# Block-local attention, then a top-2 mixture-of-experts layer with shared expert

A Trainium2 kernel in raw Bass, and a series of changes to it. Each change is traced through the code, then its result is given.

The kernel is written per engine, with semaphores as the only order between engines. Phase 1 walks 16 groups of 512 tokens through attention, a norm and the router, and scatters rows to per-expert queues while the expert weights are split into high and low parts. Phase 2 walks 135 tiles of 128 queued rows: the tensor engine computes both hidden products, `h_T` transposes the result into `bank[3]`, the scalar engine's `hidden_hi` and the vector engine's `hidden_lo` make `h_hi`, `h_lo` and `h_b`, and `tile_out` multiplies them by the output weights. The first four tiles and the last three are unrolled, and the others run four to a loop trip. Phase 3 adds the shared expert and the gathered expert rows, and normalizes.

## The inputs

The reference program's inputs, by name, type and shape:

~~~text
L0_attn_x: float32 [16, 512, 256]
L0_attn_Wq: float32 [256, 256]
L0_attn_bq: float32 [256]
L0_attn_Wk: float32 [256, 256]
L0_attn_bk: float32 [256]
L0_attn_Wv: float32 [256, 256]
L0_attn_bv: float32 [256]
L0_ffn_router_DE: float32 [256, 8]
L0_ffn_w_in_shared_FD: float32 [512, 256]
L0_ffn_w_out_shared_DF: float32 [256, 512]
L0_ffn_w_swiglu_FD: float32 [512, 256]
L0_ffn_w_in_eDF: float32 [8, 256, 512]
L0_ffn_w_swiglu_eDF: float32 [8, 256, 512]
L0_ffn_w_out_eFD: float32 [8, 512, 256]
~~~

## The kernel

This version passes the check below. Parts that the changes do not touch are left out, as marked.

~~~python
from contextlib import ExitStack
import concourse.bass as bass
from concourse import mybir
from concourse.bass import IndirectOffsetOnAxis, ds
ALU = mybir.AluOpType
ACT = mybir.ActivationFunctionType
AX = mybir.AxisListType
F32 = mybir.dt.float32
F32R = mybir.dt.float32r
BF16 = mybir.dt.bfloat16
I32 = mybir.dt.int32
U32 = mybir.dt.uint32
P = 128
D = 256
DC = D // P
F = 512
FC = F // P
HALF = 3 * F
E = 8
TOP_K = 2
TOKENS = 16 * 512
BLOCK = 32
HALVES = 2 * E
NT = 4
GROUP = NT * P
GROUPS = TOKENS // GROUP
TILES = (TOP_K * TOKENS + E * (P - 1)) // P
QBLOCKS = TOKENS // P + 1
QROWS = QBLOCKS * P
ROW = D + E
RING = 4
TAIL = (TILES - 1) // RING * RING
EPS = 1e-5
OFF_BLOCK = -1e30
BIG = 3e38
RSQRT_MAGIC = 0x5F3759DF
NEWTON = 3
def at_least(eng, sem, n):
    if not isinstance(n, int) or n > 0:
        eng.wait_ge(sem, n)
def build(nc, x, wqT, wkT, wvT, bq, bk, bv, router, w_in_shT, w_sw_shT, w_out_shT, w_in, w_sw, w_out,
          ident, mask, tri, experts, out):
    with ExitStack() as ctx:
        ends = {}
        def sb(name, shape, dt=F32):
            a = ctx.enter_context(nc.sbuf_tensor(name, shape, dt))
            ends[name] = nc.sbuf_base
            return a
        def over(name, owner, shape, last, dt=F32R):
            size = 4
            for n in shape[1:]:
                size *= n
            return nc.alloc_sbuf_tensor_at(name, shape, dtype=dt, offset=ends[owner] - 4 * last - size)
        def sem(name):
            return ctx.enter_context(nc.semaphore(name))
        bank = [ctx.enter_context(nc.psum_tensor(f"bank{i}", [P, 512], F32)) for i in range(8)]
# ... lines 57 to 127 left out
        def flat(a):
            return a.rearrange("p a b -> p (a b)")
        def f32(a):
            return a.bitcast(F32)
# ... lines 132 to 145 left out
        queues = nc.dram_tensor("queues", [E * QROWS + P, ROW], F32, kind="Internal").ap()
        x1_dram = nc.dram_tensor("x1_dram", [TOKENS, D], F32, kind="Internal").ap()
        y_dram = nc.dram_tensor("y_dram", [TILES * P, D], F32, kind="Internal").ap()
# ... lines 149 to 275 left out
        def wait_apart(eng, sem_, n):
            n = n if isinstance(n, int) else eng.snap(n)
            eng.wait_ge(ident_in, 16)
            at_least(eng, sem_, n)
        def groups(eng, body, ahead):
            for g in range(ahead):
                body(g, g % 2)
            pairs = (GROUPS - ahead) // 2
            with eng.Fori(0, pairs) as i:
                for u in range(2):
                    body(i * 2 + (ahead + u), (ahead + u) % 2)
            for g in range(ahead + 2 * pairs, GROUPS):
                body(g, g % 2)
        def stages(eng, stage):
            stage(0, 0, 0, True)
            stage(1, 1, 1, True)
            with eng.Fori(0, (GROUPS - 4) // 2) as i:
                for u in range(2):
                    stage(i * 2 + (2 + u), u, 2, True)
            stage(GROUPS - 2, 0, 2, True)
            stage(GROUPS - 1, 1, 2, False)
        @block.sync
        def _(sp):
# ... lines 299 to 311 left out
            def phase1(g, par):
                if not (isinstance(g, int) and g < 2):
                    store_x1(g - 2, par)
                if not (isinstance(g, int) and g == 0):
                    if not (isinstance(g, int) and g + 1 == GROUPS):
                        sp.wait_ge(y_ok, g)
                        sp.dma_start(x_sb[1 - par], x_g[g + 1] if isinstance(g, int) else x_g[ds(g + 1, 1)].rearrange("a p t d -> p (a t) d"))\
                          .then_inc(x_in[1 - par], 16)
                    load_half(g - 1, w_raw)
            def load_half(g, raw):
                at_least(sp, w_lo_ok, g)
                for i, src in enumerate((wi_g, ws_g)):
                    sp.dma_start(raw[:, i * F:(i + 1) * F], src[:, ds(g, 1), :].rearrange("p a f -> p (a f)")).then_inc(expert_in, 16)
                sp.dma_start(raw[:, 2 * F:3 * F].rearrange("p (c d) -> p c d", d=D),
                             wo_g[:, ds(g, 1), :, :].rearrange("p a c d -> p (a c) d")).then_inc(expert_in, 16)
            def store_x1(g, par):
                sp.wait_ge(x1_act, g + 1)
                sp.wait_ge(x1_dve, g + 1)
                dst = x1_g[g] if isinstance(g, int) else x1_g[ds(g, 1)].rearrange("a p t d -> p (a t) d")
                sp.dma_start(dst, x1row[par][:, :, 0:D]).then_inc(x1_stored[par], 16)
            sp.wait_ge(qkv_lo_ok, 3)
            phase1(0, 0)
# ... lines 334 to 346 left out
            for e in range(E):
                end = sp.value_load(end_i[0:1, e:e + 1], min_val=e * QROWS, max_val=e * QROWS + TOKENS)
                sp.dma_start(queues[ds(end, P), :], zero_row[:, :]).then_inc(padded, 16)
            for s in range(2):
                sp.wait_ge(scattered[s], 16 * TOP_K * NT * GROUPS // 2)
# ... lines 352 to 356 left out
            def load_xs(t, r):
                if not (isinstance(t, int) and t < RING):
                    sp.wait_ge(xsT_ps, t - RING + 1)
                    sp.wait_ge(gate_ok, t - RING + 1)
                b = sp.value_load(tile_bi[0:1, ds(t, 1)], min_val=0, max_val=E * QBLOCKS)
                sp.dma_start(xs[r], queues[ds(b * P, P), :]).then_inc(xs_in[r], 16)
            def store_y(t, r):
                sp.wait_ge(y2_ok, t + 1)
                sp.dma_start(y_dram[ds(t * P, P), :], y2[r]).then_inc(y_stored[r], 16)
            for t in range(RING):
                load_xs(t, t)
# ... lines 368 to 376 left out
            def z_load(g, par):
                if not isinstance(g, int) or g >= 2:
                    sp.wait_ge(z1T_ps, g - 1)
                    sp.wait_ge(za_ok, g - 1)
                src = x1_g[g] if isinstance(g, int) else x1_g[ds(g, 1)].rearrange("a p t d -> p (a t) d")
                sp.dma_start(z1[par], src).then_inc(z1_in[par], 16)
            def z_store(g):
                sp.wait_ge(o_ok, g + 1)
                dst = out_g[g] if isinstance(g, int) else out_g[ds(g, 1)].rearrange("a p t d -> p (a t) d")
                sp.dma_start(dst, o_sb[:, :, :]).then_inc(o_stored, 16)
            def phase3(g, par):
                z_load(g, par)
                if not isinstance(g, int) or g >= 2:
                    z_store(g - 2)
# ... lines 391 to 404 left out
        def _(pool):
# ... lines 406 to 409 left out
            def scatter(g, par):
                wait_apart(pool, gates_ok, g + 1)
                for k in range(TOP_K):
                    for t in range(NT):
                        pool.indirect_dma_start(
                            out=queues, out_offset=IndirectOffsetOnAxis(ap=slot_i[:, par, k, t:t + 1], axis=0),
                            in_=x1row[par][:, t, :], in_offset=None).then_inc(scattered[par], 16)
            def split_expert(g, raw=w_raw):
                pool.wait_ge(w_hi_ok, g + 1)
                pool.tensor_tensor(w_lo[:, ds(g, 1), :].rearrange("p a n -> p (a n)"), raw[:, :],
                                   f32(w_hi[:, ds(g, 1), :].rearrange("p a n -> p (a n)")), ALU.subtract).then_inc(w_lo_ok, 1)
            def add_bias(g, par):
                pool.wait_ge(xT_ps, g * DC + DC)
                pool.tensor_tensor(x_sb[par], x_sb[par], bv_sb[:, :].unsqueeze(1).to_broadcast([P, NT, D]),
                                   ALU.add).then_inc(x_bias_ok, 1)
            def phase1(g, par):
                add_bias(g, par)
                if not (isinstance(g, int) and g < 2):
                    split_expert(g - 2)
                    scatter(g - 2, par)
# ... lines 430 to 435 left out
            n = 0
            for m, src in enumerate((w_in_shT, w_sw_shT, w_out_shT)):
                k = src.shape[0] // P
                for half in range(2):
                    c = slice(half * k // 2, (half + 1) * k // 2)
                    rows = shared_raw.rearrange("p (k n) -> p k n", k=k // 2)
                    if n > 0:
                        pool.wait_ge(shared_lo_ok, n)
                    pool.dma_start(rows,
                                   src.rearrange("(h k p) n -> h p k n", h=2, p=P)[half]).then_inc(shared_in, 16)
                    n += 1
                    pool.wait_ge(shared_in, 16 * n)
                    pool.tensor_copy(shared_hi[m][:, c, :], rows).then_inc(shared_hi_ok, 1)
                    pool.wait_ge(shared_hi_ok, n)
                    pool.tensor_tensor(shared_lo[m][:, c, :], rows, f32(shared_hi[m][:, c, :]), ALU.subtract).then_inc(shared_lo_ok, 1)
            for r in range(RING):
                pool.wait_ge(y_stored[r], 16 * len(range(r, TILES, RING)))
            def gather(g, par):
                pool.wait_ge(zc_ok, g + 1)
                pool.tensor_copy(group_slots[par][:, :], yslot_i[:, ds(g * (TOP_K * NT), TOP_K * NT)]).then_inc(slots_here, 1)
                wait_apart(pool, slots_here, g + 1)
                for j in range(TOP_K * NT):
                    ix = group_slots[par][:, j:j + 1]
                    pool.indirect_dma_start(
                        out=yg[par][:, j, :], out_offset=None, in_=y_dram,
                        in_offset=IndirectOffsetOnAxis(ap=ix, axis=0)).then_inc(gathered[par], 16)
            def pair(g, par):
                if isinstance(g, int):
                    pool.wait_ge(gathered[par], 16 * TOP_K * NT * (g // 2 + 1))
                else:
                    pool.wait_ge(gathered[par], (g - par) * (8 * TOP_K * NT) + 16 * TOP_K * NT)
                pool.tensor_tensor(yg[par][:, 0:NT, :], yg[par][:, 0:NT, :], yg[par][:, NT:2 * NT, :], ALU.add).then_inc(pair_ok, 1)
            def gather_and_pair(g, par):
                gather(g, par)
                if not (isinstance(g, int) and g == 0):
                    pair(g - 1, 1 - par)
# ... lines 472 to 474 left out
        def _(pe):
            def chunk_transposes(rows, dst, k):
                for t in range(NT):
                    mm = pe.transpose(dst[:, t * P:(t + 1) * P], rows[:, t, k * P:(k + 1) * P], ident_sb[:, :])
                return mm
            def project(w, dst, c, sig, w_ready):
                if w_ready:
                    pe.wait_ge(qkv_lo_ok, w + 1)
                for n, (wp, rows) in enumerate(((w_qkv_hi, xT_hi), (w_qkv_lo, xT_hi), (w_qkv_hi, xT_lo))):
                    for k in range(DC):
                        mm = pe.matmul(dst[:, :], wp[:, w * DC + k, c * P:(c + 1) * P], rows[:, k, :],
                                       start=(n == 0 and k == 0), stop=(n == 2 and k == DC - 1))
                mm.then_inc(sig, 1)
            def probs_T(g):
                pe.wait_ge(p_ok, g + 1)
                for t in range(NT):
                    mm = pe.transpose(bank[2][:, t * P:(t + 1) * P], p_sb[:, t, :], ident_sb[:, :])
                mm.then_inc(pT_ps, 1)
            def probs_v(g):
                pe.wait_ge(pT_ok, g + 1)
                pe.wait_ge(v_ok, g + 1)
                for t in range(NT):
                    mm = pe.matmul(bank[5 + t // 2][:, (t % 2) * D:(t % 2 + 1) * D], pT[:, t, :], v_sb[:, t, :],
                                   start=True, stop=True)
                    if t % 2:
                        mm.then_inc(pv_ps, 1)
            def x1_T(g, par):
                pe.wait_ge(x1_act, g + 1)
                pe.wait_ge(x1_dve, g + 1)
                for k in range(DC):
                    mm = chunk_transposes(x1row[par], bank[5 + k], k)
                mm.then_inc(x1T_ps, 1)
            def logits(g):
                pe.wait_ge(x1T_act, g + 1)
                pe.wait_ge(x1T_dve, g + 1)
                for t in range(NT):
                    for k in range(DC):
                        mm = pe.matmul(bank[7][:, t * E:(t + 1) * E], x1T[:, k, t * P:(t + 1) * P], router_sb[:, k, :],
                                       start=(k == 0), stop=(k == DC - 1))
                mm.then_inc(logit_ps, 1)
            def ranks(g):
                pe.wait_ge(chosen_ok, g + 1)
                ch = chosen[:, :, :].rearrange("p t e -> p (t e)")
                rk = bank[7][:, 64:64 + NT * E]
                pe.matmul(rk, trib[:, 0, :], ch, start=True, stop=False, skip_group_check=True)
                for s in range(1, NT):
                    pe.matmul(bank[7][:, 64 + s * E:64 + NT * E], trib[:, 1, :], ch[:, 0:(NT - s) * E],
                              start=False, stop=(s == NT - 1), skip_group_check=True)
                for t in range(NT):
                    mm = pe.matmul(bank[7][:, 128:128 + E], trib[:, 1, :], ch[:, t * E:(t + 1) * E],
                                   start=(t == 0), stop=(t == NT - 1), skip_group_check=True)
                mm.then_inc(rank_ps, 1)
            def stage(g, par, prev, more):
# ... lines 528 to 532 left out
                pe.wait_ge(x_lo_ok, g + 1)
                at_least(pe, v_ok, g)
                project(0, bank[3], 0, q_ps, not prev)
                if prev:
# ... lines 537 to 547 left out
                for t in range(NT):
                    for n, (rows, w) in enumerate(((xT_hi, w_qkv_hi), (xT_hi, w_qkv_lo), (xT_lo, w_qkv_hi))):
                        for k in range(DC):
                            mm = pe.matmul(bank[3 + t // 2][:, (t % 2) * D:(t % 2 + 1) * D], rows[:, k, t * P:(t + 1) * P],
                                           w[:, 2 * DC + k, :], start=(n == 0 and k == 0), stop=(n == 2 and k == DC - 1))
                mm.then_inc(v_ps, 1)
                pe.wait_ge(k_ok, g + 1)
                at_least(pe, pT_ok, g)
                for t in range(NT):
                    for k in range(DC):
                        c = slice(t * P, (t + 1) * P)
                        mm = pe.matmul(bank[2][:, c], qT[:, k, c], kT[:, k, c], start=(k == 0), stop=(k == DC - 1))
                mm.then_inc(s_ps, 1)
                if more:
                    x_T(g + 1, 1 - par, 0)
                if prev:
                    x1_T(g - 1, 1 - par)
                if more:
                    x_T(g + 1, 1 - par, 1)
            def x_T(g, par, k):
                pe.wait_ge(x_in[par], (g - par) * 8 + 16)
                chunk_transposes(x_sb[par], bank[k], k).then_inc(xT_ps, 1)
            pe.wait_ge(ident_in, 16)
            x_T(0, 0, 0)
            x_T(0, 0, 1)
            stages(pe, stage)
            last = GROUPS - 1
            logits(last - 1)
            probs_T(last)
            probs_v(last)
            ranks(last - 1)
            x1_T(last, last % 2)
            logits(last)
            ranks(last)
            pe.wait_ge(count_ok, GROUPS)
            pe.wait_ge(place_ok, GROUPS)
            pe.wait_ge(w_lo_ok, GROUPS)
            pe.wait_ge(tables_ok, 1)
            def xs_T(t, r):
                pe.wait_ge(xs_in[r], 16 * (t // RING + 1) if isinstance(t, int) else (t - r) * (16 // RING) + 16)
                at_least(pe, xs_lo_ok, t)
                for k in range(DC):
                    mm = pe.transpose(bank[0][:, k * P:(k + 1) * P], xs[r][:, k * P:(k + 1) * P], ident_sb[:, :])
                mm.then_inc(xsT_ps, 1)
            def hidden(t, r, first, dst, e, sig, free):
                at_least(pe, free, t)
                for n, (rows, w) in enumerate(((xs_hi, w_hi), (xs_lo, w_hi), (xs_b, w_lo))):
                    for k in range(DC):
                        mm = pe.matmul(dst[:, :], rows[r % 2][:, k, :],
                                       w[:, ds(e * 2 + k, 1), first:first + F].rearrange("p a f -> p (a f)"),
                                       start=(n == 0 and k == 0), stop=(n == 2 and k == DC - 1))
                mm.then_inc(sig, 1)
            def h_T(t):
                pe.wait_ge(h_ok, t + 1)
                at_least(pe, h_lo_ok, t)
                for c in range(FC):
                    mm = pe.transpose(bank[3][:, c * P:(c + 1) * P], h2[:, c * P:(c + 1) * P], ident_sb[:, :])
                mm.then_inc(hT_ps, 1)
            def tile_out(t, r, e):
                pe.wait_ge(h_hi_ok, t + 1)
                if not isinstance(t, int) or t >= 2:
                    pe.wait_ge(y2_ok, t - 1)
                for n, (rows, w) in enumerate(((h_hi, w_hi), (h_lo, w_hi), (h_b, w_lo))):
                    if n > 0:
                        pe.wait_ge((h_lo_ok, h_b_ok)[n - 1], t + 1)
                    for c in range(FC):
                        first = 2 * F + (c % 2) * D
                        mm = pe.matmul(bank[4 + r % 2][:, 0:D], rows[:, c, :],
                                       w[:, ds(e * 2 + c // 2, 1), first:first + D].rearrange("p a f -> p (a f)"),
                                       start=(n == 0 and c == 0), stop=(n == 2 and c == FC - 1))
                mm.then_inc(y_ps, 1)
            def experts_of(t):
                both = pe.value_load(tile_ei[0:1, ds(t, 1)], min_val=0, max_val=E * E - 1)
                return ((both >> (E.bit_length() - 1)).with_bounds(min_val=0, max_val=E - 1),
                        (both & (E - 1)).with_bounds(min_val=0, max_val=E - 1))
            def tile(t, r, e, e_prev, prev, ahead):
                if prev:
                    h_T(t - 1)
                if e is None:
                    e_prev, e = experts_of(t)
                hidden(t, r, F, bank[2], e, sw_ps, h_ok)
                e_next = experts_of(t + 1)[1] if ahead > 0 else None
                if prev:
                    tile_out(t - 1, (r - 1) % RING, e_prev)
                if ahead > 1:
                    xs_T(t + 2, (r + 2) % RING)
                if ahead > 0:
                    hidden_in(t + 1, (r + 1) % RING, e_next)
                return e, e_next
            def hidden_in(t, r, e):
                pe.wait_ge(xs_lo_ok, t + 1)
                hidden(t, r, 0, bank[1], e, mid_ps, act_ok)
            def tiles(first, n, prev, left):
                e = e_prev = None
                for r in range(n):
                    e_prev, e = tile(first + r, r, e, e_prev, prev or r > 0, left + n - 1 - r)
            xs_T(0, 0)
            xs_T(1, 1)
            hidden_in(0, 0, experts_of(0)[1])
            tiles(0, RING, False, 2)
            with pe.Fori(1, TAIL // RING) as i:
                tiles(i * RING, RING, True, 2)
            tiles(TAIL, TILES - TAIL, True, 0)
            h_T(TILES - 1)
            tile_out(TILES - 1, (TILES - 1) % RING, experts_of(TILES - 1)[1])
            def z1_T(g, par):
                pe.wait_ge(z1_in[par], (g - par) * 8 + 16)
                at_least(pe, z1_lo_ok, g)
                for k in range(DC):
                    mm = chunk_transposes(z1[par], bank[k], k)
                mm.then_inc(z1T_ps, 1)
            def shared_out(g):
                at_least(pe, za_ok, g)
                for half in range(2):
                    for c in range(FC):
                        if half == 0:
                            pe.wait_ge(h3_lo_ok, g * FC + (c + 1))
                        for t in (half, 2 + half):
                            for n, (rows, w) in enumerate(((h3_hi, shared_hi), (h3_hi, shared_lo), (h3_lo, shared_hi))):
                                mm = pe.matmul(bank[6 + t // 2][:, half * D:(half + 1) * D], rows[:, c, t * P:(t + 1) * P],
                                               w[2][:, c, :], start=(c == 0 and n == 0), stop=(c == FC - 1 and n == 2))
                mm.then_inc(o_ps, 1)
            def shared_hidden(g):
                pe.wait_ge(z1_lo_ok, g + 1)
                for c in range(FC):
                    for m, b, sig, free in ((0, 2, mid3_ps, act3_ok), (1, 4, sw3_ps, h3_ok)):
                        if not isinstance(g, int) or g * FC + c >= 2:
                            pe.wait_ge(free, g * FC + (c - 1))
                        for n, (w, rows) in enumerate(((shared_hi, z1_hi), (shared_lo, z1_hi), (shared_hi, z1_lo))):
                            for k in range(DC):
                                mm = pe.matmul(bank[b + c % 2][:, :], w[m][:, k, c * P:(c + 1) * P], rows[:, k, :],
                                               start=(n == 0 and k == 0), stop=(n == 2 and k == DC - 1))
                        mm.then_inc(sig, 1)
            def phase3(g, par):
                z1_T(g, par)
                if isinstance(g, int) and g == 0:
                    pe.wait_ge(y2_ok, TILES)
                    pe.wait_ge(shared_lo_ok, 6)
                if not (isinstance(g, int) and g == 0):
                    shared_out(g - 1)
                shared_hidden(g)
# ... lines 689 to 691 left out
        def _(act):
            def probs(g):
                act.wait_ge(s_ok, g + 1)
                at_least(act, pT_ps, g)
                at_least(act, rinv_ok, g)
                for t in range(NT):
                    a = act.activation(p_sb[:, t, :], s_sb[:, t, :], ACT.Exp, bias=nmax[:, t:t + 1], scale=-1.0,
                                       accum_out=rsum[:, t:t + 1])
                a.then_inc(p_ok, 1)
            def probs_T(g):
                act.wait_ge(pT_ps, g + 1)
                at_least(act, pv_ps, g * 2)
                act.activation(pT[:, :, :].rearrange("p t k -> p (t k)"), bank[2][:, :], ACT.Copy).then_inc(pT_ok, 1)
            def x1_T(g):
                act.wait_ge(x1T_ps, g + 1)
                act.activation(x1T[:, 0, :], bank[5][:, :], ACT.Copy).then_inc(x1T_act, 1)
            def gate_exp(g):
                act.wait_ge(logit_ok, g + 1)
                at_least(act, en1_ok, g)
                act.activation(en[:, :, :], logit[:, :, :], ACT.Exp, scale=-1.0).then_inc(en_ok, 1)
            def split_expert(g, raw=w_raw):
                act.wait_ge(expert_in, g * 48 + 48)
                act.activation(w_hi[:, ds(g, 1), :].rearrange("p a n -> p (a n)"), raw[:, :], ACT.Copy).then_inc(w_hi_ok, 1)
            def norm_apply1(g, par):
                act.wait_ge(shift_ok[0], g + 1)
                for t in range(NT // 2):
                    a = act.activation(x1row[par][:, t, 0:D], x1row[par][:, t, 0:D], ACT.Identity,
                                       bias=shift[:, t:t + 1], scale=rs[:, t:t + 1])
                a.then_inc(x1_act, 1)
            def x_hi(g, k):
                act.wait_ge(xT_ps, g * DC + (k + 1))
                act.activation(xT_hi[:, k, :], bank[k][:, :], ACT.Copy).then_inc(x_hi_ok, 1)
            def stage(g, par, prev, more):
                if prev:
# ... lines 726 to 741 left out
                for c in range(2):
                    a = act.activation(v_sb[:, 2 * c:2 * c + 2, :].rearrange("p t e -> p (t e)"), bank[3 + c][:, :], ACT.Copy)
                a.then_inc(v_ok, 1)
                if prev:
                    norm_apply1(g - 1, 1 - par)
                if more:
                    x_hi(g + 1, 0)
                if prev:
                    x1_T(g - 1)
                if more:
                    x_hi(g + 1, 1)
            for i in range(3):
                c = slice(i * DC * D, (i + 1) * DC * D)
                act.wait_ge(attn_in[i], 16)
                act.activation(flat(w_qkv_hi[:, :, :])[:, c], w_raw[:, c], ACT.Copy).then_inc(qkv_hi_ok, 1)
            x_hi(0, 0)
            x_hi(0, 1)
            act.wait_ge(const_in, 16 * 7)
            stages(act, stage)
            last = GROUPS - 1
            probs(last)
            probs_T(last)
            gate_exp(last - 1)
            split_expert(last - 1)
            norm_apply1(last, 1)
            x1_T(last)
            gate_exp(last)
            split_expert(last, w_raw_last)
            def rows_hi(t, r):
                act.wait_ge(xsT_ps, t + 1)
                act.activation(xs_hi[r % 2][:, :, :].rearrange("p k c -> p (k c)"), bank[0][:, 0:D], ACT.Copy).then_inc(xs_hi_ok, 1)
            def silu(t, r):
                act.wait_ge(mid_ps, t + 1)
                act.wait_ge(gate_ok, t + 1)
                at_least(act, h_ok, t)
                act.activation(act2, bank[1][:, :], ACT.Silu, scale=gate[r % 2][:, 0:1]).then_inc(act_ok, 1)
            def hidden_hi(t, r):
                act.wait_ge(hT_ps, t + 1)
                act.activation(h_hi[:, :, :].rearrange("p c k -> p (c k)"), bank[3][:, :], ACT.Copy).then_inc(h_hi_ok, 1)
            def copy_out(t, r):
                act.wait_ge(y_ps, t + 1)
                if not isinstance(t, int) or t >= RING:
                    act.wait_ge(y_stored[r], (t - r) * (16 // RING))
                act.activation(y2[r], bank[4 + r % 2][:, 0:D], ACT.Copy).then_inc(y2_ok, 1)
            def tile(t, r, prev, ahead):
                if ahead:
                    rows_hi(t + 1, (r + 1) % RING)
                silu(t, r)
                if prev:
                    hidden_hi(t - 1, (r - 1) % RING)
                    copy_out(t - 1, (r - 1) % RING)
            rows_hi(0, 0)
            for t in range(RING):
                tile(t, t, t > 0, True)
            with act.Fori(1, TAIL // RING) as i:
                for r in range(RING):
                    tile(i * RING + r, r, True, True)
            for t in range(TAIL, TILES):
                tile(t, t % RING, True, t < TILES - 1)
            hidden_hi(TILES - 1, (TILES - 1) % RING)
            copy_out(TILES - 1, (TILES - 1) % RING)
            def shared_act(g):
                act.wait_ge(z1T_ps, g + 1)
                for k in range(DC):
                    a = act.activation(z1_hi[:, k, :], bank[k][:, :], ACT.Copy)
                a.then_inc(z1_hi_ok, 1)
                if not (isinstance(g, int) and g < 2):
                    norm_apply(g - 2)
                for c in range(FC):
                    act.wait_ge(mid3_ps, g * FC + (c + 1))
                    if not isinstance(g, int) or g * FC + c >= 2:
                        act.wait_ge(h3_ok, g * FC + (c - 1))
                    act.activation(act3[c % 2], bank[2 + c % 2][:, :], ACT.Silu).then_inc(act3_ok, 1)
                    if c > 0:
                        shared_h_hi(g, c - 1)
                shared_h_hi(g, FC - 1)
            def shared_h_hi(g, c):
                act.wait_ge(h3_ok, g * FC + (c + 1))
                act.activation(h3_hi[:, c, :], h3[c % 2], ACT.Copy).then_inc(h3_hi_ok, 1)
            def norm_apply(g):
                act.wait_ge(shift_ok[1], g + 1)
                at_least(act, o_stored, g * 16)
                for t in range(NT):
                    a = act.activation(o_sb[:, t, :], z_sb[:, t, :], ACT.Identity, bias=shift[:, t:t + 1], scale=rs[:, t:t + 1])
                a.then_inc(o_ok, 1)
# ... lines 827 to 833 left out
        def _(dve):
            def x_lo(g):
                for k in range(DC):
                    dve.wait_ge(x_hi_ok, g * DC + (k + 1))
                    i = dve.tensor_tensor(xT_lo[:, k, :], bank[k][:, :], f32(xT_hi[:, k, :]), ALU.subtract)
                i.then_inc(x_lo_ok, 1)
# ... lines 840 to 848 left out
            def norm_stats(which, n, src):
                for t in range(NT):
                    i = dve.bn_stats(stats[:, t, :], src[:, t, :])
                i.then_inc(stats_ok[which], 1)
                wait_apart(dve, stats_ok[which], n)
                for t in range(NT):
                    i = dve.bn_aggr(mv[:, t, :], stats[:, t, :])
                i.then_inc(mv_ok[which], 1)
# ... lines 857 to 896 left out
            def x1_T(g):
                dve.wait_ge(x1T_ps, g + 1)
                dve.tensor_copy(x1T[:, 1, :], bank[6][:, :]).then_inc(x1T_dve, 1)
            def choose(g, par):
                dve.wait_ge(logit_ps, g + 1)
                at_least(dve, en_ok, g)
                dve.tensor_copy(logit[:, :, :].rearrange("p t e -> p (t e)"), bank[7][:, 0:NT * E]).then_inc(logit_ok, 1)
                wait_apart(dve, logit_ok, g + 1)
# ... lines 905 to 913 left out
                dve.wait_ge(topf_ok, g + 1)
                sel_g = sel[:, ds(g, 1), :, :].rearrange("p a j e -> p (a j) e")
                dve.tensor_tensor(sel_g,
                                  exp_sb[:, 0, :].unsqueeze(1).to_broadcast([P, TOP_K * NT, E]),
                                  topf[:, :, :].rearrange("p k t -> p (k t)").unsqueeze(2).to_broadcast([P, TOP_K * NT, E]),
                                  ALU.is_equal).then_inc(sel_ok, 1)
                dve.wait_ge(sel_ok, g + 1)
                at_least(dve, rank_ps, g)
                dve.tensor_tensor(chosen[:, :, :], sel_g[:, 0:NT, :], sel_g[:, NT:2 * NT, :], ALU.add).then_inc(chosen_ok, 1)
            def gates(g, par):
                dve.wait_ge(en_ok, g + 1)
                dve.tensor_scalar(en[:, :, :], en[:, :, :], 1.0, None, ALU.add).then_inc(en1_ok, 1)
                dve.wait_ge(en1_ok, g + 1)
                dve.reciprocal(x1row[par][:, :, D:ROW], en[:, :, :]).then_inc(gates_ok, 1)
            def place_rows(g, par):
                dve.wait_ge(rank_ps, g + 1)
                at_least(dve, place2_ok, g)
                dve.tensor_tensor(place[:, :, :], bank[7][:, 64:64 + NT * E].rearrange("p (t e) -> p t e", t=NT),
                                  count[:, :].unsqueeze(1).to_broadcast([P, NT, E]), ALU.add).then_inc(place_ok, 1)
                dve.wait_ge(place_ok, g + 1)
                dve.tensor_tensor(count[:, :], bank[7][:, 128:128 + E], count[:, :], ALU.add).then_inc(count_ok, 1)
                sel_g = sel[:, ds(g, 1), :, :].rearrange("p a j e -> p (a j) e")
                for k in range(TOP_K):
                    i = dve.tensor_tensor(place2[:, k, :, :], sel_g[:, k * NT:(k + 1) * NT, :], place[:, :, :], ALU.mult)
                i.then_inc(place2_ok, 1)
                dve.wait_ge(place2_ok, g + 1)
                slot_g = slot_f[:, ds(g, 1), :].rearrange("p a j -> p (a j)")
                dve.tensor_reduce(slot_g, place2[:, :, :, :].rearrange("p k t e -> p (k t) e"), AX.X, ALU.add)\
                   .then_inc(slotf_ok, 1)
# ... lines 943 to 946 left out
            def scores(g):
                wait_apart(dve, s_ps, g + 1)
                at_least(dve, pT_ps, g)
                for t in range(NT):
                    i = dve.tensor_tensor_reduce(s_sb[:, t, :], bank[2][:, t * P:(t + 1) * P], mask_sb[:, :], -1.0, BIG,
                                                 ALU.add, ALU.min, nmax[:, t:t + 1])
                i.then_inc(s_ok, 1)
# ... lines 954 to 985 left out
            def step(i):
                steps[0] += 1
                i.then_inc(t_step, 1)
                dve.wait_ge(t_step, steps[0])
# ... lines 990 to 1011 left out
                                   ends.unsqueeze(1).to_broadcast([P, TILES, E]), ALU.is_ge))
            step(dve.tensor_reduce(tile_e, past[0:1, :, 1:E + 1], AX.X, ALU.add))
            step(dve.tensor_scalar(tile_e, tile_e, float(E - 1), None, ALU.min))
            step(dve.tensor_copy(tile_ei[:, 0:1], tile_e[:, 0:1]))
            step(dve.scalar_tensor_tensor(out=tile_ei[:, 1:TILES], in0=tile_e[:, 0:TILES - 1], scalar=float(E),
                                          in1=tile_e[:, 1:TILES], op0=ALU.mult, op1=ALU.add))
            step(dve.tensor_scalar(hop[:, :], hop[:, :], -1.0, float(QBLOCKS), ALU.mult, ALU.add))
            step(dve.tensor_tensor(walk[0:1, :, :], past[0:1, :, 1:E + 1],
                                   hop[0:1, :].unsqueeze(1).to_broadcast([1, TILES, E]), ALU.mult))
            step(dve.tensor_reduce(tile_b, walk[0:1, :, :], AX.X, ALU.add))
            step(dve.tensor_tensor(tile_b, tile_b, tile_no[0:1, :], ALU.add))
            dve.tensor_scalar(tile_bi, tile_b, float(E * QBLOCKS), None, ALU.min).then_inc(tables_ok, 1)
            step(dve.tensor_tensor(onehot, past[:, :, 0:E], past[:, :, 1:E + 1], ALU.subtract))
            step(dve.tensor_tensor(ysel[:, :, :], sel[:, :, :, :].rearrange("p g j e -> p (g j) e"),
                                   base_d[:, :].unsqueeze(1).to_broadcast([P, GROUPS * TOP_K * NT, E]), ALU.mult))
            yslot = s_sb[:, 0, :]
            step(dve.tensor_reduce(yslot, ysel[:, :, :], AX.X, ALU.add))
            dve.tensor_tensor(yslot_i, yslot,
                              slot_f[:, :, :].rearrange("p g j -> p (g j)"), ALU.add).then_inc(yslot_ok, 1)
            def gate_of(t, r):
                dve.wait_ge(xs_in[r], 16 * (t // RING + 1) if isinstance(t, int) else (t - r) * (16 // RING) + 16)
                at_least(dve, gate_ok, t)
                dve.tensor_tensor(gate_j[:, :], xs[r][:, D:ROW], onehot[:, ds(t, 1), :].rearrange("p a e -> p (a e)"),
                                  ALU.mult).then_inc(gatej_ok, 1)
                dve.wait_ge(gatej_ok, t + 1)
                dve.tensor_reduce(gate[r % 2][:, 0:1], gate_j[:, :], AX.X, ALU.add).then_inc(gate_ok, 1)
            def rows_lo(t, r):
                dve.wait_ge(xs_hi_ok, t + 1)
                dve.tensor_tensor(xs_lo[r % 2][:, :, :].rearrange("p k c -> p (k c)"), bank[0][:, 0:D],
                                  f32(xs_hi[r % 2][:, :, :].rearrange("p k c -> p (k c)")), ALU.subtract)
                dve.tensor_copy(xs_b[r % 2][:, :, :].rearrange("p k c -> p (k c)"),
                                f32(xs_hi[r % 2][:, :, :].rearrange("p k c -> p (k c)"))).then_inc(xs_lo_ok, 1)
            def hidden_lo(t, r):
                dve.wait_ge(h_hi_ok, t + 1)
                dve.tensor_tensor(h_lo[:, :, :].rearrange("p c k -> p (c k)"), bank[3][:, :],
                                  f32(h_hi[:, :, :].rearrange("p c k -> p (c k)")), ALU.subtract).then_inc(h_lo_ok, 1)
                dve.tensor_copy(h_b.rearrange("p c k -> p (c k)"),
                                f32(h_hi[:, :, :].rearrange("p c k -> p (c k)"))).then_inc(h_b_ok, 1)
            def product(t, r):
                dve.wait_ge(act_ok, t + 1)
                dve.wait_ge(sw_ps, t + 1)
                dve.wait_ge(gate_ok, t + 1)
                at_least(dve, hT_ps, t)
                dve.scalar_tensor_tensor(out=h2, in0=bank[2][:, :], scalar=gate[r % 2][:, 0:1],
                                         in1=act2, op0=ALU.mult, op1=ALU.mult).then_inc(h_ok, 1)
            def tile(t, r, prev, ahead):
                if ahead:
                    gate_of(t + 1, (r + 1) % RING)
                    rows_lo(t + 1, (r + 1) % RING)
                if prev:
                    hidden_lo(t - 1, (r - 1) % RING)
                product(t, r)
            gate_of(0, 0)
            rows_lo(0, 0)
            for t in range(RING):
                tile(t, t, t > 0, True)
            with dve.Fori(1, TAIL // RING) as i:
                for r in range(RING):
                    tile(i * RING + r, r, True, True)
            for t in range(TAIL, TILES):
                tile(t, t % RING, True, t < TILES - 1)
            hidden_lo(TILES - 1, (TILES - 1) % RING)
            def add_shared(g, par):
                dve.wait_ge(o_ps, g + 1)
                dve.wait_ge(z1_in[par], (g - par) * 8 + 16)
                at_least(dve, o_ok, g)
                for c in range(2):
                    i = dve.tensor_tensor(z_sb[:, 2 * c:2 * c + 2, :], bank[6 + c][:, :].rearrange("p (t d) -> p t d", t=2),
                                          z1[par][:, 2 * c:2 * c + 2, :], ALU.add)
                i.then_inc(za_ok, 1)
            def add_experts(g, par):
                dve.wait_ge(za_ok, g + 1)
                dve.wait_ge(pair_ok, g + 1)
                dve.tensor_tensor(z_sb[:, :, :], z_sb[:, :, :], yg[par][:, 0:NT, :], ALU.add).then_inc(zc_ok, 1)
            def stats_of_sum(g):
                dve.wait_ge(zc_ok, g + 3)
                norm_stats(1, g + 1, z_sb)
            def z1_lo_of(g):
                dve.wait_ge(z1_hi_ok, g + 1)
                for k in range(DC):
                    i = dve.tensor_tensor(z1_lo[:, k, :], bank[k][:, :], f32(z1_hi[:, k, :]), ALU.subtract)
                i.then_inc(z1_lo_ok, 1)
            def shared_product(g, c):
                dve.wait_ge(act3_ok, g * FC + (c + 1))
                dve.wait_ge(sw3_ps, g * FC + (c + 1))
                if not isinstance(g, int) or g * FC + c >= 2:
                    dve.wait_ge(h3_lo_ok, g * FC + (c - 1))
                dve.tensor_tensor(h3[c % 2], bank[4 + c % 2][:, :], act3[c % 2], ALU.mult).then_inc(h3_ok, 1)
            def shared_lo_of(g, c):
                dve.wait_ge(h3_hi_ok, g * FC + (c + 1))
                dve.tensor_tensor(h3_lo[:, c, :], h3[c % 2], f32(h3_hi[:, c, :]), ALU.subtract).then_inc(h3_lo_ok, 1)
# ... lines 1103 to 1126 left out
OUT_SHAPE = (16, 512, 256)
def kernel(L0_attn_x, L0_attn_Wq, L0_attn_bq, L0_attn_Wk, L0_attn_bk, L0_attn_Wv, L0_attn_bv, L0_ffn_router_DE,
# ... lines 1129 to 1147 left out
    for name, a in feeds.items():
        a = np.ascontiguousarray(a)
        arrays[f"in_{name}"] = a
        args[name] = nc.dram_tensor(f"in_{name}", a.shape, mybir.dt.from_np(a.dtype), kind="ExternalInput").ap()
    args["out"] = nc.dram_tensor("out_0", OUT_SHAPE, F32, kind="ExternalOutput").ap()
# ... lines 1153 to 1155 left out
~~~

## The check

Each version is built for the chip and then run in the instruction-level simulator with its race detector on. The run must end, and the outputs must be finite and agree with the reference within bounds. A version can fail by a data race (a PSUM bank conflict among them), a semaphore race, a deadlock, NaN or inf, wrong values, a read of memory that it has not written, or a refusal by the build. The simulator fills memory that was never written with NaN and refuses most reads of bytes that still belong to an earlier tile.

## Change 1, to the kernel above

~~~diff
--- before.py
+++ after.py
@@ -607,15 +607,16 @@
                 pe.wait_ge(h_hi_ok, t + 1)
                 if not isinstance(t, int) or t >= 2:
                     pe.wait_ge(y2_ok, t - 1)
-                for n, (rows, w) in enumerate(((h_hi, w_hi), (h_lo, w_hi), (h_b, w_lo))):
+                for n, (rows, w) in enumerate(((h_hi, w_hi_e), (h_lo, w_hi_e), (h_b, w_lo_e))):
                     if n > 0:
                         pe.wait_ge((h_lo_ok, h_b_ok)[n - 1], t + 1)
                     for c in range(FC):
-                        first = 2 * F + (c % 2) * D
+                        first = c // 2 * HALF + 2 * F + (c % 2) * D
                         mm = pe.matmul(bank[4 + r % 2][:, 0:D], rows[:, c, :],
-                                       w[:, ds(e * 2 + c // 2, 1), first:first + D].rearrange("p a f -> p (a f)"),
+                                       w[:, ds(e, 1), first:first + D].rearrange("p a f -> p (a f)"),
                                        start=(n == 0 and c == 0), stop=(n == 2 and c == FC - 1))
                 mm.then_inc(y_ps, 1)
+            w_hi_e, w_lo_e = (w[:, :, :].rearrange("p (e h) n -> p e (h n)", h=2) for w in (w_hi, w_lo))
             def experts_of(t):
                 both = pe.value_load(tile_ei[0:1, ds(t, 1)], min_val=0, max_val=E * E - 1)
                 return ((both >> (E.bit_length() - 1)).with_bounds(min_val=0, max_val=E - 1),
@@ -778,6 +779,9 @@
             def hidden_hi(t, r):
                 act.wait_ge(hT_ps, t + 1)
                 act.activation(h_hi[:, :, :].rearrange("p c k -> p (c k)"), bank[3][:, :], ACT.Copy).then_inc(h_hi_ok, 1)
+                act.wait_ge(h_hi_ok, t + 1)
+                act.activation(h_b.rearrange("p c k -> p (c k)"), f32(h_hi[:, :, :].rearrange("p c k -> p (c k)")),
+                               ACT.Copy).then_inc(h_b_ok, 1)
             def copy_out(t, r):
                 act.wait_ge(y_ps, t + 1)
                 if not isinstance(t, int) or t >= RING:
@@ -1045,8 +1049,6 @@
                 dve.wait_ge(h_hi_ok, t + 1)
                 dve.tensor_tensor(h_lo[:, :, :].rearrange("p c k -> p (c k)"), bank[3][:, :],
                                   f32(h_hi[:, :, :].rearrange("p c k -> p (c k)")), ALU.subtract).then_inc(h_lo_ok, 1)
-                dve.tensor_copy(h_b.rearrange("p c k -> p (c k)"),
-                                f32(h_hi[:, :, :].rearrange("p c k -> p (c k)"))).then_inc(h_b_ok, 1)
             def product(t, r):
                 dve.wait_ge(act_ok, t + 1)
                 dve.wait_ge(sw_ps, t + 1)
~~~

The change moves the `h_b` copy from `hidden_lo` to `hidden_hi`, and makes `tile_out` read its weights through per-expert views `w_hi_e` and `w_lo_e`. Two things are to be checked: whether `ds(e, 1)` with the new `first` selects the same weight columns for every `c`, and whether the scalar engine's write of `h_b` comes after the matmuls of the previous `tile_out` have read it.

Row `g` of `w_hi` holds one half expert: `load_half` fills three slices of `F` columns, so `HALF` is 1536. The old index named row `e * 2 + c // 2`, columns from `2 * F + (c % 2) * D`. The view joins rows 2e and 2e + 1 into 3072 columns, and `first` for `c` = 0 to 3 is 1024, 1280, 2560 and 2816; the last slice ends at 3072. Both forms start at column (2e + c // 2) * 1536 + 1024 + (c % 2) * 256 of the partition.

`hidden_hi(t)` waits for `hT_ps` at `t + 1`, raised by the last transpose of `h_T(t)`. The tensor engine issues `tile_out(t - 1)` in `tile(t)`, before that transpose. The Trainium skill, "TensorE: Matmul & The Clock Gate", states that matmuls start and complete in program order, so the reads of `h_b` are over. The copy waits for `h_hi_ok`, reads `h_hi` rather than `bank[3]`, and raises `h_b_ok` once per tile, the count `tile_out` awaits.

Verdict: it passes the check.

Result: the version passed the check.

## Change 2, on top of change 1

~~~diff
--- before.py
+++ after.py
@@ -591,10 +591,10 @@
                 mm.then_inc(xsT_ps, 1)
             def hidden(t, r, first, dst, e, sig, free):
                 at_least(pe, free, t)
-                for n, (rows, w) in enumerate(((xs_hi, w_hi), (xs_lo, w_hi), (xs_b, w_lo))):
+                for n, (rows, w) in enumerate(((xs_hi, w_hi_e), (xs_lo, w_hi_e), (xs_b, w_lo_e))):
                     for k in range(DC):
-                        mm = pe.matmul(dst[:, :], rows[r % 2][:, k, :],
-                                       w[:, ds(e * 2 + k, 1), first:first + F].rearrange("p a f -> p (a f)"),
+                        c = k * HALF + first
+                        mm = pe.matmul(dst[:, :], rows[r % 2][:, k, :], w[:, ds(e, 1), c:c + F].rearrange("p a f -> p (a f)"),
                                        start=(n == 0 and k == 0), stop=(n == 2 and k == DC - 1))
                 mm.then_inc(sig, 1)
             def h_T(t):
~~~

The change makes `hidden` read its weights through the per-expert views `w_hi_e` and `w_lo_e`, with the chunk `k` moved into the column offset. Two things are to be checked: whether `c = k * HALF + first` names the same `F` columns of expert `e` for both values of `first`, and whether `w_hi_e` and `w_lo_e` are bound before the first call of `hidden`.

`hidden` is called with `first` = `F` from `tile` and 0 from `hidden_in`. The old index took row `e * 2 + k`, columns `first` to `first + F`. In the view, expert `e` owns 2 * 1536 = 3072 columns and half `k` begins at `k * HALF`. So `c` is 0 and 1536 for `first` 0, and 512 and 2048 for `first` 512; the largest slice ends at 2560. Both forms start (2e + k) * 1536 + `first` columns into the partition, and `DC` = 2 matches the `h=2` of the view. `xs_b` stays paired with the low part, and `start` and `stop` still frame six matmuls.

The version it starts from assigns `w_hi_e, w_lo_e` between `tile_out` and `experts_of`, and `hidden` looks the names up only when called. The first call comes through `hidden_in(0, 0, experts_of(0)[1])`, after the `def` of `tiles`, so both are bound. The views name the same bytes, and `pe.wait_ge(w_lo_ok, GROUPS)` still puts all 16 halves before these reads.

Verdict: it passes the check.

Result: the version passed the check.

## Change 3, to the kernel above

~~~diff
--- before.py
+++ after.py
@@ -778,6 +778,9 @@
             def hidden_hi(t, r):
                 act.wait_ge(hT_ps, t + 1)
                 act.activation(h_hi[:, :, :].rearrange("p c k -> p (c k)"), bank[3][:, :], ACT.Copy).then_inc(h_hi_ok, 1)
+                act.wait_ge(h_hi_ok, t + 1)
+                act.activation(h_b.rearrange("p c k -> p (c k)"), f32(h_hi[:, :, :].rearrange("p c k -> p (c k)")),
+                               ACT.Copy).then_inc(h_b_ok, 1)
             def copy_out(t, r):
                 act.wait_ge(y_ps, t + 1)
                 if not isinstance(t, int) or t >= RING:
@@ -1045,8 +1048,6 @@
                 dve.wait_ge(h_hi_ok, t + 1)
                 dve.tensor_tensor(h_lo[:, :, :].rearrange("p c k -> p (c k)"), bank[3][:, :],
                                   f32(h_hi[:, :, :].rearrange("p c k -> p (c k)")), ALU.subtract).then_inc(h_lo_ok, 1)
-                dve.tensor_copy(h_b.rearrange("p c k -> p (c k)"),
-                                f32(h_hi[:, :, :].rearrange("p c k -> p (c k)"))).then_inc(h_b_ok, 1)
             def product(t, r):
                 dve.wait_ge(act_ok, t + 1)
                 dve.wait_ge(sw_ps, t + 1)
~~~

The change moves the copy of `h_hi` into `h_b`, with its increment of `h_b_ok`, from the vector engine's `hidden_lo` to the scalar engine's `hidden_hi`. Two things are to be checked: whether the wait on `hT_ps` places the new write of `h_b` after the previous `tile_out` has read it, and whether the copy reads `h_hi` only once its write has landed and before its next overwrite.

`h_b` is read by the third group of matmuls in `tile_out(t - 1)`, issued in the tensor engine's `tile(t)`. `h_T(t)` is issued after it, at the head of `tile(t + 1)` or after the last tile, and its last transpose raises `hT_ps` to `t + 1`. The Trainium skill, "TensorE: Matmul & The Clock Gate", states that matmuls complete in program order. `act.wait_ge(hT_ps, t + 1)` therefore stands between those reads and the scalar engine's new write.

`h_hi` is written by the first activation, which raises `h_hi_ok`; `act.wait_ge(h_hi_ok, t + 1)` holds the copy until that write has landed. The next write of `h_hi`, in `hidden_hi(t + 1)`, needs `hT_ps` at `t + 2` from `h_T(t + 1)`. Before issuing that, the tensor engine passed `tile_out(t)`, whose third group waits for `h_b_ok` at `t + 1`, the copy's own completion.

`hidden_hi` runs once for each of the 135 tiles, so the counts match, and the copy reads `h_hi`, leaving `bank[3]` to the vector subtract.

Verdict: it passes the check.

Result: the version passed the check.

## Change 4, on top of change 3

~~~diff
--- before.py
+++ after.py
@@ -1048,6 +1048,8 @@
                 dve.wait_ge(h_hi_ok, t + 1)
                 dve.tensor_tensor(h_lo[:, :, :].rearrange("p c k -> p (c k)"), bank[3][:, :],
                                   f32(h_hi[:, :, :].rearrange("p c k -> p (c k)")), ALU.subtract).then_inc(h_lo_ok, 1)
+                dve.tensor_copy(h_b.rearrange("p c k -> p (c k)"),
+                                f32(h_hi[:, :, :].rearrange("p c k -> p (c k)"))).then_inc(h_b_ok, 1)
             def product(t, r):
                 dve.wait_ge(act_ok, t + 1)
                 dve.wait_ge(sw_ps, t + 1)
~~~

The change puts the vector engine's copy of `h_hi` into `h_b`, with its increment of `h_b_ok`, back into `hidden_lo` beside the scalar engine's copy in `hidden_hi`. Two things are to be checked: whether the two engines' writes of `h_b` are ordered against each other, and whether `tile_out`'s wait for `h_b_ok` at `t + 1` covers every write of `h_b` for tile `t`.

At tile 0 the first activation of `hidden_hi(0)` raises `h_hi_ok` to 1. On the scalar engine `act.wait_ge(h_hi_ok, t + 1)` then lets its copy write `h_b`. On the vector engine `dve.wait_ge(h_hi_ok, t + 1)` lets the subtract run, and the restored `tensor_copy` behind it writes the same 512 columns of `h_b`. Both writers are released by the same count of one semaphore. The scalar copy waits for `hT_ps` and `h_hi_ok`, neither of which the vector engine raises after its copy, and the vector copy does not wait for `h_b_ok`. The two writes are unordered, which is a data race on `h_b`.

The count is a second fault. `h_b_ok` now rises by 2 per tile while `tile_out(t)` waits for `t + 1`. Tile 0 accepts either copy; from tile 1 on, the 2t earlier increments already satisfy the wait, so the third group can read the previous tile's `h_b` on a chip too. The pair of writes is met first, since `tile_out(0)` still needs one copy to finish before that group.

Verdict: it fails with a data race.

Result: the version failed with a data race.

~~~text
RaceCondition: Single-core race (core 0)
WRITE(pT) without proper synchronization with prior op WRITE(pT) which is DVE instruction #993, but this WRITE is only synchronized with DVE instructions through #987.
Prior Instruction I-5214 : DVE TensorCopy out=[dt.bfloat16@pT_set:[[1024, 128], [1, 512]]] in=[dt.float32@h_hi_51_set:[[512, 128], [1, 512]]]  update:S[h_b_ok]++1
Current Instruction I-4153 : ACT Activation wait:S[h_hi_ok]>=1 out=[dt.bfloat16@pT_set:[[1024, 128], [1, 512]]] in=[dt.float32@h_hi_51_set:[[512, 128], [1, 512]], 0, 1, 0] func=ActivationFunctionType.Copy  update:S[h_b_ok]++1
~~~
